# Reordering of the front end, first normalisation and first key/query products across the tensor, vector and scalar queues, with split low-part weight preparation

A Trainium2 kernel in raw Bass, reviewed for correctness before it was run.

## The reference

~~~python
import numpy as np
import jax
import jax.numpy as jnp
def _softmax(x, axis=-1):
    return jax.nn.softmax(x, axis=axis)
def _gelu(x):
    return jax.nn.gelu(x, approximate=True)
def _silu(x):
    return jax.nn.silu(x)
def _sigmoid(x):
    return jax.nn.sigmoid(x)
def _layernorm(x, axis=-1, eps=1e-05):
    m = jnp.mean(x, axis=axis, keepdims=True)
    v = jnp.var(x, axis=axis, keepdims=True)
    return (x - m) / jnp.sqrt(v + eps)
def _scatter_add(tgt, idx, src, axis=0):
    return tgt.at[idx].add(src)
def _segment_sum(src, seg, n):
    return jax.ops.segment_sum(src, seg, n)
kernel_name = 'mk_vit_tower_cls_d1_tok_img768_r4_7d6f1a'
def setup_inputs(seed: int=0):
    np.random.seed(seed)
    _w = jnp.asarray
    def _rec_inputs():
        import jax
        import jax.numpy as jnp
        _rk = jax.random.key(seed)
        x = -9.30917e-05 + 1.0002 * jax.random.normal(jax.random.fold_in(_rk, 1), (16, 3, 96, 96), jnp.float32)
        cls_tok = 0.02 * jax.random.normal(jax.random.fold_in(_rk, 5), (1, 1, 192), jnp.float32)
        return (x, cls_tok)
    x, cls_tok = _rec_inputs()
    def _L0_tok_setup():
        import jax, jax.numpy as jnp
        import numpy as np
        PATCH = 16
        EPS = 1e-05
        def _shift(x, pad_spec):
            l, r, t, b = pad_spec
            H, W = (x.shape[2], x.shape[3])
            xp = jnp.pad(x, ((0, 0), (0, 0), (max(t, 0), max(b, 0)), (max(l, 0), max(r, 0))))
            h0 = -t if t < 0 else 0
            w0 = -l if l < 0 else 0
            return xp[:, :, h0:h0 + H, w0:w0 + W]
        key = jax.random.key(seed)
        k1, k2 = jax.random.split(key)
        B, C, H, Wd = (32, 3, 224, 224)
        patch_dim = PATCH * PATCH * 5 * C
        dim = 192
        x = jax.random.normal(k1, (B, C, H, Wd), dtype=jnp.float32)
        ln_gamma = jnp.ones((patch_dim,), dtype=jnp.float32)
        ln_beta = jnp.zeros((patch_dim,), dtype=jnp.float32)
        W = jax.random.normal(k2, (patch_dim, dim), dtype=jnp.float32) * patch_dim ** (-0.5)
        b = jnp.zeros((dim,), dtype=jnp.float32)
        return {'x': x, 'ln_gamma': ln_gamma, 'ln_beta': ln_beta, 'W': W, 'b': b}
    _L0_tok_all = _L0_tok_setup()
    _L0_tok_in = {k: v for k, v in _L0_tok_all.items() if k in ('ln_gamma', 'ln_beta', 'W', 'b')}
    del _L0_tok_all
    def _L0_attn_setup():
        import jax, jax.numpy as jnp
        import numpy as np
        B, T, D, H, MAX_REL = (4, 512, 192, 12, 128)
        HD = D // H
        key = jax.random.key(seed)
        ks = jax.random.split(key, 10)
        s = 0.02
        return {'x': jax.random.normal(ks[0], (B, T, D), dtype=jnp.float32), 'w_q': jax.random.normal(ks[1], (D, D), dtype=jnp.float32) * s, 'b_q': jnp.zeros((D,), dtype=jnp.float32), 'w_k': jax.random.normal(ks[2], (D, D), dtype=jnp.float32) * s, 'b_k': jnp.zeros((D,), dtype=jnp.float32), 'w_v': jax.random.normal(ks[3], (D, D), dtype=jnp.float32) * s, 'b_v': jnp.zeros((D,), dtype=jnp.float32), 'w_o': jax.random.normal(ks[4], (D, D), dtype=jnp.float32) * s, 'b_o': jnp.zeros((D,), dtype=jnp.float32), 'bias_table': jax.random.normal(ks[5], (2 * MAX_REL + 1, H), dtype=jnp.float32) * s}
    _L0_attn_all = _L0_attn_setup()
    _L0_attn_in = {k: v for k, v in _L0_attn_all.items() if k in ('w_q', 'b_q', 'w_k', 'b_k', 'w_v', 'b_v', 'w_o', 'b_o', 'bias_table')}
    del _L0_attn_all
    def _L0_ffn_setup():
        import jax, jax.numpy as jnp
        import numpy as np
        B, S, D = (4, 256, 192)
        E = 8
        H = 192
        HS = 768
        TOPK_ROUTED = 2
        key = jax.random.key(seed)
        ks = jax.random.split(key, 10)
        w = lambda k, shape: jax.random.normal(k, shape, dtype=jnp.float32) * 0.02
        return {'x': jax.random.normal(ks[0], (B, S, D), dtype=jnp.float32), 'router_w': w(ks[1], (D, E)), 'w_gate': w(ks[2], (E, D, H)), 'w_up': w(ks[3], (E, D, H)), 'w_down': w(ks[4], (E, H, D)), 'ws_gate': w(ks[5], (D, HS)), 'ws_up': w(ks[6], (D, HS)), 'ws_down': w(ks[7], (HS, D)), 'sg_w': w(ks[8], (D, 1)), 'sg_b': jnp.zeros((1,), jnp.float32)}
    _L0_ffn_all = _L0_ffn_setup()
    _L0_ffn_in = {k: v for k, v in _L0_ffn_all.items() if k in ('router_w', 'w_gate', 'w_up', 'w_down', 'ws_gate', 'ws_up', 'ws_down', 'sg_w', 'sg_b')}
    del _L0_ffn_all
    return {'x': x, 'cls_tok': cls_tok, 'L0_tok_ln_gamma': _L0_tok_in['ln_gamma'], 'L0_tok_ln_beta': _L0_tok_in['ln_beta'], 'L0_tok_W': _L0_tok_in['W'], 'L0_tok_b': _L0_tok_in['b'], 'L0_attn_w_q': _L0_attn_in['w_q'], 'L0_attn_b_q': _L0_attn_in['b_q'], 'L0_attn_w_k': _L0_attn_in['w_k'], 'L0_attn_b_k': _L0_attn_in['b_k'], 'L0_attn_w_v': _L0_attn_in['w_v'], 'L0_attn_b_v': _L0_attn_in['b_v'], 'L0_attn_w_o': _L0_attn_in['w_o'], 'L0_attn_b_o': _L0_attn_in['b_o'], 'L0_attn_bias_table': _L0_attn_in['bias_table'], 'L0_ffn_router_w': _L0_ffn_in['router_w'], 'L0_ffn_w_gate': _L0_ffn_in['w_gate'], 'L0_ffn_w_up': _L0_ffn_in['w_up'], 'L0_ffn_w_down': _L0_ffn_in['w_down'], 'L0_ffn_ws_gate': _L0_ffn_in['ws_gate'], 'L0_ffn_ws_up': _L0_ffn_in['ws_up'], 'L0_ffn_ws_down': _L0_ffn_in['ws_down'], 'L0_ffn_sg_w': _L0_ffn_in['sg_w'], 'L0_ffn_sg_b': _L0_ffn_in['sg_b']}
def reference(x, cls_tok, L0_tok_ln_gamma, L0_tok_ln_beta, L0_tok_W, L0_tok_b, L0_attn_w_q, L0_attn_b_q, L0_attn_w_k, L0_attn_b_k, L0_attn_w_v, L0_attn_b_v, L0_attn_w_o, L0_attn_b_o, L0_attn_bias_table, L0_ffn_router_w, L0_ffn_w_gate, L0_ffn_w_up, L0_ffn_w_down, L0_ffn_ws_gate, L0_ffn_ws_up, L0_ffn_ws_down, L0_ffn_sg_w, L0_ffn_sg_b):
    import jax
    import jax.numpy as jnp
    def _L0_tok_ref(x, ln_gamma, ln_beta, W, b):
        import jax, jax.numpy as jnp
        import numpy as np
        PATCH = 16
        EPS = 1e-05
        def _shift(x, pad_spec):
            l, r, t, b = pad_spec
            H, W = (x.shape[2], x.shape[3])
            xp = jnp.pad(x, ((0, 0), (0, 0), (max(t, 0), max(b, 0)), (max(l, 0), max(r, 0))))
            h0 = -t if t < 0 else 0
            w0 = -l if l < 0 else 0
            return xp[:, :, h0:h0 + H, w0:w0 + W]
        shifts = [(1, -1, 0, 0), (-1, 1, 0, 0), (0, 0, 1, -1), (0, 0, -1, 1)]
        xs = jnp.concatenate([x] + [_shift(x, s) for s in shifts], axis=1)
        B, C5, H, Wd = xs.shape
        h, w = (H // PATCH, Wd // PATCH)
        t = xs.reshape(B, C5, h, PATCH, w, PATCH)
        t = t.transpose(0, 2, 4, 3, 5, 1)
        t = t.reshape(B, h * w, PATCH * PATCH * C5)
        mu = jnp.mean(t, axis=-1, keepdims=True)
        var = jnp.var(t, axis=-1, keepdims=True)
        tn = (t - mu) * jax.lax.rsqrt(var + EPS) * ln_gamma + ln_beta
        return jnp.einsum('bnp,pd->bnd', tn, W) + b
    def _L0_attn_ref(x, w_q, b_q, w_k, b_k, w_v, b_v, w_o, b_o, bias_table):
        import jax, jax.numpy as jnp
        import numpy as np
        B, T, D, H, MAX_REL = (4, 512, 192, 12, 128)
        HD = D // H
        Bn, Tn, Dn = x.shape
        max_rel = (bias_table.shape[0] - 1) // 2
        idx = jnp.arange(Tn)[:, None] - jnp.arange(Tn)[None, :]
        idx = jnp.clip(idx, -max_rel, max_rel) + max_rel
        mask = bias_table[idx].mean(-1)
        q = (x @ w_q.T + b_q).reshape(Bn, Tn, H, HD)
        k = (x @ w_k.T + b_k).reshape(Bn, Tn, H, HD)
        v = (x @ w_v.T + b_v).reshape(Bn, Tn, H, HD)
        scale = 1.0 / jnp.sqrt(jnp.asarray(HD, dtype=x.dtype))
        scores = jnp.einsum('bqhd,bkhd->bhqk', q, k) * scale + mask[None, None]
        attn = jax.nn.softmax(scores, axis=-1)
        ctx = jnp.einsum('bhqk,bkhd->bqhd', attn, v).reshape(Bn, Tn, Dn)
        return ctx @ w_o.T + b_o
    def _L0_ffn_ref(x, router_w, w_gate, w_up, w_down, ws_gate, ws_up, ws_down, sg_w, sg_b):
        import jax, jax.numpy as jnp
        import numpy as np
        B, S, D = (4, 256, 192)
        E = 8
        H = 192
        HS = 768
        TOPK_ROUTED = 2
        probs = jax.nn.softmax(x @ router_w, axis=-1)
        gates, idx = jax.lax.top_k(probs, TOPK_ROUTED)
        gates = gates / jnp.sum(gates, axis=-1, keepdims=True)
        n_exp = router_w.shape[1]
        dense_g = jnp.sum(jax.nn.one_hot(idx, n_exp, dtype=x.dtype) * gates[..., None], axis=-2)
        g = jax.nn.silu(jnp.einsum('bsd,edh->bseh', x, w_gate))
        u = jnp.einsum('bsd,edh->bseh', x, w_up)
        expert_out = jnp.einsum('bseh,ehd->bsed', g * u, w_down)
        routed = jnp.einsum('bse,bsed->bsd', dense_g, expert_out)
        shared = jax.nn.silu(x @ ws_gate) * (x @ ws_up) @ ws_down
        alpha = jax.nn.sigmoid(x @ sg_w + sg_b)
        return alpha * shared + (1.0 - alpha) * routed
    h = _L0_tok_ref(x, L0_tok_ln_gamma, L0_tok_ln_beta, L0_tok_W, L0_tok_b)
    h = jnp.concatenate([jnp.broadcast_to(cls_tok, (h.shape[0], 1, h.shape[2])), h], axis=1)
    h = h + _L0_attn_ref(_layernorm(h, axis=-1), L0_attn_w_q, L0_attn_b_q, L0_attn_w_k, L0_attn_b_k, L0_attn_w_v, L0_attn_b_v, L0_attn_w_o, L0_attn_b_o, L0_attn_bias_table)
    h = h + _L0_ffn_ref(_layernorm(h, axis=-1), L0_ffn_router_w, L0_ffn_w_gate, L0_ffn_w_up, L0_ffn_w_down, L0_ffn_ws_gate, L0_ffn_ws_up, L0_ffn_ws_down, L0_ffn_sg_w, L0_ffn_sg_b)
    return h
_drawn_inputs = setup_inputs
def setup_inputs(seed=0):
    import zlib
    import numpy as np
    out = dict(_drawn_inputs(seed))
    spreads = {'L0_tok_ln_gamma': (1.0, 0.2),
     'L0_tok_ln_beta': (0.0, 0.1),
     'L0_tok_b': (0.0, 0.1),
     'L0_attn_b_q': (0.0, 0.8),
     'L0_attn_b_k': (0.0, 0.8),
     'L0_attn_b_v': (0.0, 0.279),
     'L0_attn_b_o': (0.0, 0.1)}
    factors = {'cls_tok': 8.0,
     'L0_attn_w_q': 8.0,
     'L0_attn_w_k': 8.0,
     'L0_attn_w_v': 3.985,
     'L0_attn_bias_table': 8.0,
     'L0_ffn_router_w': 8.0,
     'L0_ffn_w_gate': 8.0,
     'L0_ffn_w_up': 8.0,
     'L0_ffn_w_down': 8.0,
     'L0_ffn_ws_gate': 5.576,
     'L0_ffn_ws_up': 5.551,
     'L0_ffn_ws_down': 5.555,
     'L0_ffn_sg_w': 8.0}
    for name, (base, spread) in spreads.items():
        noise = np.random.default_rng([zlib.crc32(name.encode()), seed]).standard_normal(out[name].shape)
        drawn = base * np.exp(spread * noise) if base else spread * noise
        out[name] = jnp.asarray(drawn.astype(out[name].dtype))
    for name, factor in factors.items():
        out[name] = (out[name] * factor).astype(out[name].dtype)
    return out
~~~

## The kernel before

This version passed the check below.

Parts that the change does not touch are left out, as marked.

~~~python
from contextlib import ExitStack
import concourse.bass as bass
from concourse import mybir
F32 = mybir.dt.float32
F16 = mybir.dt.float16
ALU = mybir.AluOpType
ACT = mybir.ActivationFunctionType
AX = mybir.AxisListType
P = 128
IMAGES, POSITIONS, D = 16, 37, 192
N = IMAGES * POSITIONS
HALF = N // 2
TILES = 5
NPAD = TILES * P
REST = N - 4 * P
PATCH_DIM = 16 * 16 * 15
EPS = 1e-5
INNER, RING, RK = 6, 2, 96
CHUNKS = INNER + RING
SHIFTS = 5
HEADS, HD = 12, 16
GROUPS, LANES = 3, 4
BLOCK = GROUPS * POSITIONS
QROWS = 64 + POSITIONS
PAIRS = IMAGES // 2
HV = HD + 1
VW = GROUPS * HV
VROW = LANES * VW
VTILE, VTILES = 112, 6
VFULL = 2 * VTILE
QC, KC, VC, OC, RC = 0, 384, 768, 960, 1152
AW = RC + 9
QA, KA, QB, KB, VP = 0, 128, 256, 384, 512
RP = VP + RC - VC
PW = RP + 9
CROWS = 97
EXPERTS, HID, SHARED = 8, 192, 768
FT = (SHARED + EXPERTS * HID) // P
ST = SHARED // P
PIECES = 3
PT_ = FT // PIECES
SX, SW, SPIX, SPW, SK, SH, QKS = 64.0, 64.0, 16.0, 256.0, 16.0, 16.0, 64.0
XW = SX * SW
GATE_STEP = 7
STEADY = [(k, m) for m in range(2) for k in range(5)]
FIRST = [(0, 0), (1, 0), (0, 1), (1, 1)] + [(k, m) for k in range(2, 5) for m in range(2)]
LOW_STEPS = (10, 11, 13, 14, 19, 20)
ABUF = 3
CONSTS = 128 + 2 * CHUNKS + 1 + D + GROUPS + EXPERTS
FRONT = 3 * P
NORMS = ((0, range(0, 5), 4), (10, range(0, 3), 9), (10, range(3, 5), 14), (20, range(0, 3), 19),
# ... lines 52 to 62 left out
def vit_kernel(nc, x_inner, x_ring, w_inner, w_ring, gb, consts, j_rev, ind, tok_b, cls, tab,
               aw_a, aw_b, aw_c, f_a, f_b, f_d, gate_rows, out):
    with ExitStack() as ctx:
        def sb(name, shape, dt=F32):
            return ctx.enter_context(nc.sbuf_tensor(name, shape, dt))
        def sem(name):
            return ctx.enter_context(nc.semaphore(name))
        PS = ctx.enter_context(nc.psum_tensor("PS", [P, 8, 512], F32))
# ... lines 71 to 90 left out
        tabs = sb("tabs", [QROWS, POSITIONS, HEADS])
        one = sb("one", [P, 1])
        oneh = sb("oneh", [P, 1], F16)
        xhl = sb("xhl", [P, CHUNKS * NPAD])
# ... lines 95 to 99 left out
        WHC = CHUNKS * (D + 1) // 2
# ... lines 101 to 107 left out
        csum = sb("csum", [P, D])
        small = sb("small", [P, 48, TILES])
        t1 = sb("t1", [P, TILES, D])
        h1 = sb("h1", [P, TILES, D])
# ... lines 112 to 116 left out
        XC = sb("XC", [CROWS, NPAD], F16)
        YC = wring[:, :, :].rearrange("p r d -> p (r d)")[:, 0:NPAD // 2].bitcast(F16)
        XO = sb("XO", [CROWS, P], F16)
        CA, CC = wef[:, 0:NPAD], wef[0:CROWS, NPAD:2 * NPAD]
        awst = sb("awst", [P, 3, AW])
        WAh, WAl, WB = (sb(n, [P, PW], F16) for n in ("WAh", "WAl", "WB"))
        WC = sb("WC", [CROWS, PW], F16)
        kodd = sb("kodd", [P, 1])
        keven = sb("keven", [P, 1])
        KFC = 2 * LANES * 4 * BLOCK
# ... lines 127 to 132 left out
        v_rows = nc.dram_tensor("v_rows_dram", (N, VROW), F32).ap()
        SCOLS = 2 * BLOCK
# ... lines 135 to 137 left out
        PT = xhl[0:BLOCK, 0:PAIRS * LANES * QROWS].rearrange("p (b r q) -> p b r q", b=PAIRS, r=LANES)
        rden = sb("rden", [QROWS, PAIRS // 2, 2 * LANES, GROUPS])
        cn = xs[0:QROWS, 0:PAIRS * 256].rearrange("p (b d) -> p b d", b=PAIRS)
        PC = PT_ * P
# ... lines 142 to 157 left out
        GT = sb("GT", [EXPERTS, NPAD])
# ... lines 159 to 177 left out
        names = """p_sq p_mn p_st p_bw p_cp p_cc p_main p_bias p_ta p_t p_k p_q p_v p_s p_pt p_av p_ct p_wo p_r p_gt p_gu p_dn p_end
                   a_first a_xh a_xsq a_s0 a_bw a_sqr a_cs a_aw a_wh a_sqrt a_hi a_k a_q a_v a_exp a_pth a_chi a_dup a_sig a_gt
                   a_fw a_silu a_ah
                   v_one v_ind v_pad v_aw0 v_kk v_xl v_fold v_ring v_wl v_mr v_awl v_stat v_c v_h v_hn v_lo  v_kb v_sg v_max v_sub
                   v_cn v_rd v_lg v_dif v_gate v_gx v_fw v_hf v_acc v_fin v_al v_bn
                   g_tab g_mk g_one g_vz g_v1 g_rows g_sg g_al""".split()
        S = {n: sem(n) for n in names}
# ... lines 185 to 318 left out
        def _(pe):
# ... lines 320 to 333 left out
            def square_rows(i):
# ... lines 335 to 337 left out
                K = P if i < 3 else RK
                for j in (2 * i, 2 * i + 1):
                    for half in (0, 1):
                        q = 64 * half + 32 * (j % 2)
                        cols = sum_half(half)
                        last = mm(PS[q:q + 32, 6 + half, 0:cols.stop - cols.start], one[0:K, :].to_broadcast([K, 32]),
                                  xsqv[0:K, j, cols], start=(i == 0), stop=(i == 3))
                if i == 3:
                    last.then_inc(S["p_sq"], 1)
            def mean_rows(i):
                if i == 0:
                    pe.wait_ge(S["a_cs"], 1)
                pe.wait_ge(S["a_xh"], i + 1)
                pe.wait_ge(S["v_xl"], i + 1)
                K = P if i < 3 else RK
# ... lines 353 to 362 left out
            def column_sums(i):
                K = P if i < 3 else RK
# ... lines 365 to 380 left out
            def patch(j, t):
                K = P if j < INNER else RK
# ... lines 383 to 394 left out
            def statistics():
# ... lines 396 to 401 left out
                last.then_inc(S["p_st"], 1)
            def column_total():
                pe.wait_ge(S["a_bw"], 1)
                mm(PS[:, 0, 0:D], one[:, :].to_broadcast([P, P]), csparts[:, :], start=True,
                   stop=True).then_inc(S["p_cc"], 1)
            pe.wait_ge(S["v_one"], 1)
# ... lines 408 to 413 left out
            patches(0)
            square_rows(1)
            mean_rows(1)
            beta_rows(2)
            patches(1)
            mean_rows(2)
            patches(2)
            beta_rows(3)
            mean_rows(3)
            square_rows(2)
            square_rows(3)
            weights_ready(3)
            column_sums(3)
            def last_patches(t):
                patch(CHUNKS - 2, t)
                patch(CHUNKS - 1, t).then_inc(S["p_main"], 1)
            def bias(t):
                if t == 0:
                    pe.wait_ge(d_rows, 80)
                if t == 4:
                    pe.wait_ge(S["a_cs"], 2)
                tok = slice(t * P, (t + 1) * P)
                mm(bias_out(t), inds[:, tok], biasrow[:, :],
                   start=(t % 2 == 0), stop=True, skip_group_check=True).then_inc(S["p_bias"], 1)
            for t in (0, 1):
                last_patches(t)
            statistics()
            last_patches(2)
            column_total()
            for t in (0, 1, 2):
                bias(t)
            for t in (3, 4):
                last_patches(t)
            for t in (3, 4):
                bias(t)
            def keep_warm(bank, n):
                for _ in range(n):
                    mm(PS[:, bank, :], WAh[:, 0:P], WAh[:, 0:512], start=True, stop=True)
            pe.wait_ge(S["a_aw"], 3)
            for name, count, n in (("v_stat", 5, 6), ("v_h", 3, 6), ("v_stat", 9, 6), ("v_stat", 10, 4)):
                pe.wait_ge(S[name], count)
                keep_warm(1, n)
            def transpose_first(n, bank, c, t):
                pe.wait_ge(S["v_hn"], TILES * n + t + 1)
                nc.tensor.transpose(PS[:, bank, c * P:(c + 1) * P], hn[:, t, 0:P], ident).then_inc(S["p_ta"], 1)
            def transpose_last(n, bank, c, t):
                pe.wait_ge(S["a_dup"], TILES * n + t + 1)
                nc.tensor.transpose(PS[:, bank, c * P:(c + 1) * P], hn[:, t, P:2 * P], ident).then_inc(S["p_t"], 1)
            def front_transposes(n, banks):
                transpose_first(n, banks[0], 0, 0)
                transpose_first(n, banks[0], 1, 1)
                transpose_last(n, banks[1], 0, 0)
                transpose_first(n, banks[0], 2, 2)
                transpose_last(n, banks[1], 1, 1)
                transpose_last(n, banks[1], 2, 2)
            def rear_transposes(n, bank):
                for t in (3, 4):
                    transpose_first(n, bank, t - 3, t)
                    transpose_last(n, bank, t - 1, t)
            front_transposes(0, (1, 2))
            keep_warm(3, 1)
            def tokens_ready(n, half, k):
                if k in (0, 2):
                    pe.wait_ge(S["a_hi"], 4 * n + 2 * half + (1 if k == 0 else 2))
                if k in (3, 4):
                    pe.wait_ge(S["v_lo"], 4 * n + 2 * half + (1 if k == 3 else 2))
            def kq_pass(f, i):
                q, g, half = kq_product(f)
                if f == 2 and i == 0:
                    pe.wait_ge(S["v_c"], TILES)
                if f == 0 and i in (0, 2, 4):
                    pe.wait_ge(S["a_aw"], 3 + 3 * (i // 2))
                    pe.wait_ge(S["v_awl"], 5 + 5 * (i // 2))
                c0 = ((KA, KB), (QA, QB))[q][g]
                if f in (0, 4):
                    tokens_ready(0, half, i)
                last = mm(PS[:, kq_bank(f), 0:HALF], wparts(c0, c0 + P)[i],
                          xparts(slice(half * HALF, (half + 1) * HALF))[i], start=(i == 0), stop=(i == 4))
                if i == 4:
                    last.then_inc(S["p_q" if q else "p_k"], 1)
            for passes in ((0, 1), (2,), (3,), (4,)):
                for f in range(4):
                    for i in passes:
                        kq_pass(f, i)
            def kq_second(f, passes=range(5)):
                if f in (5, 6) and passes[0] == 0:
                    pe.wait_ge(S["a_v"], f - 3)
                for i in passes:
                    kq_pass(f, i)
            def values(i, passes=range(5)):
                if passes[0] == 0:
                    pe.wait_ge(S["a_aw"], 10)
                    pe.wait_ge(S["v_awl"], 16)
                if passes[-1] == 4:
                    pe.wait_ge(S["a_aw"], 12)
                    pe.wait_ge(S["v_awl"], 18)
                if i >= 3:
                    pe.wait_ge(S["a_hi"], 4)
                    pe.wait_ge(S["v_lo"], 4)
                if i == 3:
# ... lines 514 to 652 left out
            def gu(i, passes=STEADY):
# ... lines 654 to 657 left out
                if i == 1 and passes[0][0] == 0:
                    pe.wait_ge(S["v_h"], 2 * TILES)
                if i >= 3 and passes[0][0] == 0:
                    pe.wait_ge(S["v_hf"], i - 1)
# ... lines 662 to 721 left out
        def _(act):
            A = nc.scalar.activation
            def squares(i):
                act.wait_ge(d_x[i], 16)
                K = P if i < 3 else RK
# ... lines 727 to 729 left out
            def pixels(i):
                act.wait_ge(d_x[i], 16)
                K = P if i < 3 else RK
# ... lines 733 to 741 left out
            act.wait_ge(S["v_one"], 1)
            A(small[:, 47, 0:1], one[:, :], ACT.Sqrt).then_inc(S["a_first"], 1)
            act.wait_ge(d_cst, 16)
            A(wh[:, :, D:D + 1].rearrange("p c o -> p (c o)"), cnt, ACT.Copy).then_inc(S["a_cs"], 1)
            act.wait_ge(d_gb, 16)
            def first_shift(i):
# ... lines 748 to 750 left out
            def weights_high(i):
                K = P if i < 3 else RK
# ... lines 753 to 773 left out
            def queries_keys_high(k):
                W, rows = high_of[k]
                act.wait_ge(d_aw[k], (16, 16, 48)[k])
                for g in (0, 1):
                    A(lane_cols(W[rows], g), head_cols(rows, k, g), ACT.Copy, scale=SW).then_inc(S["a_aw"], 1)
                A(third_packed(W[rows, QB:VP]), third_cols(rows, k), ACT.Copy, scale=SW).then_inc(S["a_aw"], 1)
            def values_high(k):
                W, rows = high_of[k]
                A(W[rows, VP:PW], awst[rows, k, VC:AW], ACT.Copy, scale=SW).then_inc(S["a_aw"], 1)
            queries_keys_high(0)
            queries_keys_high(1)
# ... lines 785 to 792 left out
            act.wait_ge(S["p_cc"], 1)
            A(csum[:, :], PS[:, 0, 0:D], ACT.Copy, scale=1.0 / 32).then_inc(S["a_cs"], 1)
            def ffn_high(p, q):
                if q == 0:
# ... lines 797 to 802 left out
            def root(k):
                row, tiles, ready = NORMS[k]
                act.wait_ge(S["v_stat"], ready)
                A(small[:, row + 1, tiles[0]:tiles[-1] + 1], small[:, row, tiles[0]:tiles[-1] + 1],
                  ACT.Sqrt).then_inc(S["a_sqrt"], 1)
            def high_parts(n, banks, part):
# ... lines 809 to 826 left out
                q, g, half = kq_product(f)
                cols = slice(half * HALF, (half + 1) * HALF)
                act.wait_ge(S["p_q" if q else "p_k"], 2 * half + g + 1)
                if f == 0:
                    act.wait_ge(S["v_kk"], 2)
                if q:
                    A(Q32[:, g, cols], PS[:, kq_bank(f), 0:HALF], ACT.Copy, scale=QKS / XW).then_inc(S["a_q"], 1)
                else:
                    A(K32[:, 0, cols], PS[:, kq_bank(f), 0:HALF], ACT.Copy, scale=keven[:, :])
                    A(K32[:, 1, cols], PS[:, kq_bank(f), 0:HALF], ACT.Copy, scale=kodd[:, :]).then_inc(S["a_k"], 1)
            def values_copy(t):
                act.wait_ge(S["p_v"], (2, 2, 3, 5, 5, 6)[t])
                if t == 0:
                    act.wait_ge(S["g_v1"], 1)
                o = values_bank(t)
                A(vsrc[0:o.shape[0], t, :, :, 0:HD], o.rearrange("p (r g d) -> p g r d", r=LANES, g=GROUPS), ACT.Copy,
                  scale=1.0 / XW).then_inc(S["a_v"], 1)
            root(0)
            for k in range(3):
                values_high(k)
            root(1)
            copies(0, range(3))
            high_parts(0, (1, 2, 1), 0)
            root(2)
            kq_high(0)
            kq_high(2)
            kq_high(3)
            copies(0, (3, 4))
            A(small[:, 46, 0:1], one[:, :], ACT.Exp)
            high_parts(0, (1, 2, 1), 1)
            for t in range(3):
                values_copy(t)
            def exps(u):
                act.wait_ge(S["v_sub"], u + 1)
                if u >= 2:
                    act.wait_ge(S["p_pt"], 2 * u - 2)
                A(prob[:, u % 2], sdif[:, u % 2], ACT.Exp, scale=1.0 / (4 * QKS)).then_inc(S["a_exp"], 1)
            exps(0)
            ffn_high(0, 0)
            kq_high(4)
            kq_high(6)
            ffn_high(0, 1)
            kq_high(7)
            ffn_high(0, 2)
            for t in (3, 4, 5):
                values_copy(t)
            exps(1)
            def ctx_high(i):
                act.wait_ge(S["p_ct"], 2 * i + 2)
                for k, (C, rows) in enumerate(((CA, P), (CC, CROWS))):
                    for pr in (0, 1):
                        last = A(pair_cols(C, 2 * i + pr, rows), pair_queries(context_bank(i), pr, k, rows), ACT.Copy)
                last.then_inc(S["a_chi"], 2)
            def weights_copy(p):
                act.wait_ge(S["p_pt"], p + 1)
                A(PT[:, p].rearrange("p r q -> p (r q)"), PS[0:BLOCK, (0, 7)[p % 2], 0:LANES * QROWS],
# ... lines 883 to 895 left out
            ctx_high(1)
            A(small[:, 46, 0:1], one[:, :], ACT.Sqrt)
            ctx_high(2)
            ctx_high(3)
# ... lines 900 to 902 left out
            root(4)
            A(small[:, 46, 0:1], one[:, :], ACT.Silu)
            def alpha_tanh():
                act.wait_ge(S["v_lg"], 1)
                A(small[:, 31, :], lg[:, :, 8], ACT.Tanh, scale=0.5).then_inc(S["a_sig"], 1)
            def gate_tanh():
                act.wait_ge(S["v_dif"], 1)
                A(small[:, 30, :], small[:, 36, :], ACT.Tanh, scale=0.5).then_inc(S["a_sig"], 1)
            def silu_step(i):
                act.wait_ge(S["p_gu"], i + 1)
# ... lines 913 to 947 left out
        def _(pool):
            G = nc.gpsimd
# ... lines 950 to 1011 left out
        def _(dve):
            V = nc.vector
            V.memset(one[:, :], 1.0)
            V.memset(oneh[:, :], 1.0).then_inc(S["v_one"], 1)
            V.memset(inds[:, :], 0.0).then_inc(S["v_ind"], 1)
# ... lines 1017 to 1030 left out
            def pixels_low(i):
                K = P if i < 3 else RK
# ... lines 1033 to 1037 left out
            def weights_low(i):
                K = P if i < 3 else RK
# ... lines 1040 to 1043 left out
            def fold(i):
                dve.wait_ge(d_w[i], 16)
                for s in range(1, SHIFTS):
                    for j in (2 * i, 2 * i + 1):
                        if s == 1:
                            dve.wait_ge(S["a_s0"], j + 1)
                        else:
                            dve.wait_ge(S["v_fold"], 2 * (SHIFTS - 1) * i + 2 * (s - 2) + j % 2 + 1)
                        V.scalar_tensor_tensor(out=we[:, j, :], in0=slabv[:, s, j, :],
                                               scalar=gbs[:, 0, s * INNER + j:s * INNER + j + 1], in1=we[:, j, :],
                                               op0=ALU.mult, op1=ALU.add).then_inc(S["v_fold"], 1)
            for i in range(3):
                fold(i)
                pixels_low(i)
                weights_low(i)
            dve.wait_ge(d_w[3], 16)
            for j in range(RING):
                V.tensor_scalar(we[0:RK, INNER + j, :], wring[0:RK, j, :], gbs[0:RK, 0, 30 + j:31 + j], None,
                                ALU.mult).then_inc(S["v_ring"], 1)
            pixels_low(3)
            weights_low(3)
            dve.wait_ge(S["p_mn"], 1)
            for half in (0, 1):
                rows = slice(64 * (1 - half), 64 * (1 - half) + 64)
                cols = sum_half(half)
                V.tensor_copy(sumrows[rows, cols], PS[rows, half, 0:cols.stop - cols.start]).then_inc(S["v_mr"], 1)
            low_of = ((WAl, WAh, slice(0, P)), (WB, WB, slice(64, P)), (WC, WC, slice(96, CROWS)))
            def queries_keys_low(k):
                W, hi, rows = low_of[k]
                dve.wait_ge(S["a_aw"], 3 * k + 3)
                for q in (0, 1):
                    for g in (0, 1):
                        V.scalar_tensor_tensor(out=lane_cols(W[rows], g)[:, q], in0=head_cols(rows, k, g)[:, q],
                                               scalar=SW, in1=lane_cols(hi[rows], g)[:, q], op0=ALU.mult,
                                               op1=ALU.subtract).then_inc(S["v_awl"], 1)
                V.scalar_tensor_tensor(out=third_packed(W[rows, QB:VP]), in0=third_cols(rows, k), scalar=SW,
                                       in1=third_packed(hi[rows, QB:VP]), op0=ALU.mult,
                                       op1=ALU.subtract).then_inc(S["v_awl"], 1)
            def values_low(k):
                W, hi, rows = low_of[k]
                dve.wait_ge(S["a_aw"], 10 + k)
                V.scalar_tensor_tensor(out=W[rows, VP:PW], in0=awst[rows, k, VC:AW], scalar=SW, in1=hi[rows, VP:PW],
                                       op0=ALU.mult, op1=ALU.subtract).then_inc(S["v_awl"], 1)
            def ffn_low(p, q):
                Ah, Al, Bw, Dh, Dl = split(p)
                k, m = divmod(q, 2)
                W, hi, st, r0 = (Al, Bw, Dl)[k], (Ah, Bw, Dh)[k], stages(p)[k], (0, 64, 0)[k]
                part = slice(3 * m, 3 * m + 3) if k == 2 else slice(m, m + 1)
                dve.wait_ge(S["a_fw"], 6 * p + q + 1)
                V.scalar_tensor_tensor(out=W[r0:P, part], in0=st[r0:P, part], scalar=SW, in1=hi[r0:P, part],
                                       op0=ALU.mult, op1=ALU.subtract).then_inc(S["v_fw"], 1)
            def up_low_half(m, c):
                _, _, Bw, _, _ = split(0)
                part = (slice(64, P), m, slice(c * PC // 2, (c + 1) * PC // 2))
                dve.wait_ge(S["a_fw"], 3 + m)
                return V.scalar_tensor_tensor(out=Bw[part], in0=stages(0)[1][part], scalar=SW, in1=Bw[part],
                                              op0=ALU.mult, op1=ALU.subtract)
            for k in range(3):
                queries_keys_low(k)
            stat = [0]
            def step(instruction):
                instruction.then_inc(S["v_stat"], 1)
                stat[0] += 1
                dve.wait_ge(S["v_stat"], stat[0])
            def rsqrt(k, scale=1.0):
                row, tiles, ready = NORMS[k]
                v, sd, r, a, b, rs, o = (small[:, row + i, tiles[0]:tiles[-1] + 1] for i in (0, 1, 2, 3, 4, 5, 9))
                assert stat[0] == ready
                dve.wait_ge(S["a_sqrt"], k + 1)
                step(V.reciprocal(r, sd))
                if scale == 1.0:
                    rs = r
                else:
                    V.tensor_scalar(rs, r, scale, None, ALU.mult)
                step(V.tensor_tensor(a, r, r, ALU.mult))
                step(V.scalar_tensor_tensor(out=b, in0=a, scalar=-0.5, in1=v, op0=ALU.mult, op1=ALU.mult))
                step(V.scalar_tensor_tensor(out=o, in0=b, scalar=1.5, in1=rs, op0=ALU.add, op1=ALU.mult))
            nmean, nsq = small[:, 6, :], small[:, 7, :]
            def centred(t):
                dve.wait_ge(S["p_main"], (2, 2, 3, 5, 5)[t])
                V.scalar_tensor_tensor(out=t1[:, t, :], in0=csum[:, :], scalar=small[:, 6, t:t + 1],
                                       in1=patch_out(t), op0=ALU.mult,
                                       op1=ALU.add).then_inc(S["v_c"], 1)
            dve.wait_ge(S["p_st"], 1)
            sums = PS[:, 1, 0:2 * TILES].rearrange("p (t k) -> p k t", k=2)
            step(V.tensor_scalar(nmean, sums[:, 0], -1.0 / (32 * PATCH_DIM), None, ALU.mult))
            step(V.scalar_tensor_tensor(out=nsq, in0=nmean, scalar=-1.0 / SPIX ** 2, in1=nmean, op0=ALU.mult,
                                        op1=ALU.mult))
            step(V.scalar_tensor_tensor(out=small[:, 3, :], in0=sums[:, 1], scalar=1.0 / (32 * PATCH_DIM), in1=nsq,
                                        op0=ALU.mult, op1=ALU.add))
            step(V.tensor_scalar(small[:, 0, :], small[:, 3, :], 0.0, EPS, ALU.max, ALU.add))
            dve.wait_ge(S["a_cs"], 2)
            for t in (0, 1):
                centred(t)
            rsqrt(0, 1.0 / (SPIX * SPW))
            bn = [0]
            def sums_of(n, tiles):
                src = (h1, h2)[n]
                for t in tiles:
                    dve.wait_ge(S["v_h"], TILES * n + t + 1)
                    V.bn_stats(bst[:, t, :], src[:, t, :]).then_inc(S["v_bn"], 1)
                    bn[0] += 1
            def residual(n, op, tiles):
                for t in tiles:
                    op(t).then_inc(S["v_h"], 1)
                sums_of(n, tiles)
            def variances(k):
                row, tiles, _ = NORMS[k]
                dve.wait_ge(S["v_bn"], bn[0])
                for t in tiles:
                    V.bn_aggr(mv[:, t, :], bst[:, t, :]).then_inc(S["v_bn"], 1)
                bn[0] += len(tiles)
                dve.wait_ge(S["v_bn"], bn[0])
                step(V.tensor_scalar(small[:, row, tiles[0]:tiles[-1] + 1], mv[:, tiles[0]:tiles[-1] + 1, 1], EPS, None,
                                     ALU.add))
            def normed(n, tiles):
                src, row = (h1, h2)[n], 10 * (n + 1)
                for t in tiles:
                    V.tensor_scalar(hn[:, t, 0:D], src[:, t, :], mv[:, t, 0:1], small[:, row + 9, t:t + 1],
                                    ALU.subtract, ALU.mult).then_inc(S["v_hn"], 1)
            def low_parts(n, banks, part):
                a, b = ((PS[:, banks[0], 0:FRONT], PS[0:64, banks[1], 0:FRONT]) if part == 0 else
                        (PS[:, banks[2], 0:2 * P], PS[0:64, banks[2], 2 * P:4 * P]))
                cols = slice(0, FRONT) if part == 0 else slice(FRONT, NPAD)
                for k, (dst, src, hi) in enumerate(((XAl[:, cols], a, XAh[:, cols]),
                                                     ((XC, YC)[n][0:64, cols], b, XB[0:64, cols]))):
                    dve.wait_ge(S["a_hi"], 4 * n + (k + 1 if part == 0 else 4))
                    V.scalar_tensor_tensor(out=dst, in0=src, scalar=SX, in1=hi, op0=ALU.mult,
                                           op1=ALU.subtract).then_inc(S["v_lo"], 1)
            def add_patches(t):
                dve.wait_ge(S["v_c"], t + 1)
                dve.wait_ge(S["p_bias"], (2, 2, 4, 4, 5)[t])
                return V.scalar_tensor_tensor(
                    out=h1[:, t, :], in0=t1[:, t, :], scalar=small[:, 9, t:t + 1],
                    in1=bias_out(t), op0=ALU.mult, op1=ALU.add)
            centred(2)
            residual(0, add_patches, (0, 1, 2))
            variances(1)
            values_low(0)
            rsqrt(1)
            normed(0, range(3))
            for t in (3, 4):
                centred(t)
            for t in (3, 4):
                add_patches(t).then_inc(S["v_h"], 1)
            def keys_third(f):
                _, _, half = kq_product(f)
                dve.wait_ge(S["p_k"], 2 * half + 2)
                V.tensor_scalar(K32[:, 2, half * HALF:(half + 1) * HALF], PS[:, kq_bank(f), 0:HALF], 0.5 / XW, None,
                                ALU.mult).then_inc(S["v_kb"], 1)
            low_parts(0, (1, 2, 1), 0)
            sums_of(0, (3, 4))
            variances(2)
            keys_third(1)
            rsqrt(2)
            normed(0, (3, 4))
            values_low(1)
            values_low(2)
            def differences(u):
                dve.wait_ge(S["p_s"], u + 1)
                s = PS[0:QROWS, 3:7, 0:SCOLS].rearrange("p r (h k) -> p r h k", k=POSITIONS)
                V.tensor_reduce(mx[:, u % 2], s, AX.X, ALU.max).then_inc(S["v_max"], 1)
                dve.wait_ge(S["v_max"], u + 1)
                if u >= 2:
                    dve.wait_ge(S["a_exp"], u - 1)
                V.tensor_tensor(sdif[:, u % 2].rearrange("p r (h k) -> p r h k", k=POSITIONS), s,
                                mx[:, u % 2].unsqueeze(3).to_broadcast([QROWS, LANES, 6, POSITIONS]),
                                ALU.subtract).then_inc(S["v_sub"], 1)
            def normalise(i):
                dve.wait_ge(S["p_av"], 2 * i + 2)
                o = PS[0:QROWS, 1 + i % 2, 0:2 * LANES * VW].rearrange("p (r g c) -> p r g c", r=2 * LANES,
                                                                              g=GROUPS)
                V.reciprocal(rden[:, i], o[:, :, :, HD]).then_inc(S["v_rd"], 1)
                dve.wait_ge(S["v_rd"], i + 1)
                V.tensor_tensor(cn[:, 2 * i:2 * i + 2, 0:D].rearrange("p k (r g d) -> p k r g d", r=LANES, g=GROUPS),
                                o[:, :, :, 0:HD].rearrange("p (k r) g d -> p k r g d", k=2),
                                rden[:, i].rearrange("p (k r) g -> p k r g", k=2).unsqueeze(4).to_broadcast(
                                    [QROWS, 2, LANES, GROUPS, HD]), ALU.mult).then_inc(S["v_cn"], 2)
            differences(0)
            low_parts(0, (1, 2, 1), 1)
            keys_third(5)
            ffn_low(0, 0)
            differences(1)
            ffn_low(0, 1)
            up_low_half(0, 0)
            differences(2)
            normalise(0)
            up_low_half(0, 1).then_inc(S["v_fw"], 1)
            differences(3)
            ffn_low(0, 3)
            normalise(1)
            normalise(2)
            for q in (4, 5):
                ffn_low(0, q)
            def add_attention(t):
                dve.wait_ge(S["p_wo"], t + 1)
                return V.scalar_tensor_tensor(
                    out=h2[:, t, :], in0=attention_out(t),
                    scalar=1.0, in1=h1[:, t, :], op0=ALU.mult, op1=ALU.add)
            normalise(3)
            for t in range(3):
                residual(1, add_attention, (t,))
            variances(3)
            V.memset(ah[:, :, N:NPAD], 0.0)
            V.memset(al[:, :, N:NPAD], 0.0).then_inc(S["v_pad"], 1)
            rsqrt(3)
            dve.wait_ge(S["p_t"], TILES)
            normed(1, range(3))
            for t in (3, 4):
                residual(1, add_attention, (t,))
            low_parts(1, (0, 1, 2), 0)
            variances(4)
            rsqrt(4)
            normed(1, (3, 4))
            gate = [0]
            def gstep(instruction):
                instruction.then_inc(S["v_gate"], 1)
                gate[0] += 1
                dve.wait_ge(S["v_gate"], gate[0])
            def over8(v):
                return v.unsqueeze(2).to_broadcast([P, TILES, 8])
            m1, s1, m2, s2, dif, both = (small[:, i, :] for i in (32, 33, 34, 35, 36, 37))
            l8 = lg[:, :, 0:8]
            rank = cst_rank[:, :].unsqueeze(1).to_broadcast([P, TILES, 8])
            def choose_first():
                dve.wait_ge(S["p_r"], 1)
                V.tensor_scalar(lg[:, :, :], PS[:, 7, 0:9 * TILES].rearrange("p (t e) -> p t e", t=TILES), 1.0 / XW,
                                None, ALU.mult).then_inc(S["v_lg"], 1)
                dve.wait_ge(S["v_lg"], 1)
                gstep(V.tensor_reduce(m1, l8, AX.X, ALU.max))
                gstep(V.tensor_tensor(g8[:, 2], l8, over8(m1), ALU.is_equal))
                gstep(V.tensor_tensor(g8[:, 3], g8[:, 2], rank, ALU.mult))
                gstep(V.tensor_reduce(s1, g8[:, 3], AX.X, ALU.max))
                gstep(V.tensor_tensor(g8[:, 4], rank, over8(s1), ALU.is_equal))
            def second_largest():
                gstep(V.scalar_tensor_tensor(out=g8[:, 5], in0=g8[:, 4], scalar=-3e38, in1=l8, op0=ALU.mult,
                                             op1=ALU.add))
                gstep(V.tensor_reduce(m2, g8[:, 5], AX.X, ALU.max))
                V.tensor_tensor(dif, m1, m2, ALU.subtract).then_inc(S["v_dif"], 1)
# ... lines 1283 to 1287 left out
            def gate_split():
                dve.wait_ge(S["a_sig"], 1)
                V.tensor_scalar(small[:, 38, :], small[:, 31, :], 0.5 / (SH * SW), 0.5 / (SH * SW), ALU.mult,
                                ALU.add).then_inc(S["v_gate"], 1)
                gate[0] += 1
                gstep(V.tensor_scalar(both, small[:, 31, :], -0.25, 0.25, ALU.mult, ALU.add))
            def gate_values():
                dve.wait_ge(S["a_sig"], 2)
                gstep(V.tensor_tensor(small[:, 40, :], small[:, 30, :], both, ALU.mult))
                V.tensor_tensor(small[:, 42, :], both, small[:, 40, :], ALU.add).then_inc(S["v_gate"], 1)
                gate[0] += 1
                gstep(V.tensor_tensor(small[:, 43, :], both, small[:, 40, :], ALU.subtract))
                V.tensor_tensor(g8[:, 9], g8[:, 4], over8(small[:, 42, :]), ALU.mult).then_inc(S["v_gate"], 1)
                gate[0] += 1
                gstep(V.tensor_tensor(g8[:, 10], g8[:, 8], over8(small[:, 43, :]), ALU.mult))
                V.tensor_tensor(Gf[:, :, :], g8[:, 9], g8[:, 10], ALU.add).then_inc(S["v_gx"], 1)
            def product(i):
# ... lines 1305 to 1327 left out
            product(1)
            low_parts(1, (0, 1, 2), 1)
            for i in range(2, 2 * FT):
                product(i)
# ... lines 1332 to 1343 left out
                if i == 2 * ST + 3:
                    dve.wait_ge(S["p_dn"], ST)
                    for t in range(TILES):
                        V.scalar_tensor_tensor(out=acc[:, t, :], in0=PS[:, t // 2, D * (t % 2):D * (t % 2) + D],
                                               scalar=small[:, 38, t:t + 1], in1=h2[:, t, :], op0=ALU.mult,
                                               op1=ALU.add).then_inc(S["v_acc"], 1)
            dve.wait_ge(S["a_ah"], 2 * FT)
# ... lines 1351 to 1376 left out
def _layouts(x, cls_tok, L0_tok_ln_gamma, L0_tok_ln_beta, L0_tok_W, L0_tok_b, L0_attn_w_q, L0_attn_b_q, L0_attn_w_k,
# ... lines 1378 to 1402 left out
    consts = np.concatenate([
        np.eye(P), cnt, np.where(rows % 32 < HD, 0, -SK / XW)[:, None], np.tile(own, (1, LANES)),
# ... lines 1405 to 1434 left out
def kernel(**inputs):
# ... lines 1436 to 1440 left out
    for name, a in _layouts(**{k: _np.asarray(v) for k, v in inputs.items()}).items():
        a = _np.ascontiguousarray(a)
        arrays[f"in_{name}_dram"] = a
        aps[name] = nc.dram_tensor(f"in_{name}_dram", a.shape, mybir.dt.from_np(a.dtype), kind="ExternalInput").ap()
    out = nc.dram_tensor("out_0_dram", (N, D), F32, kind="ExternalOutput").ap()
    gate_rows = nc.dram_tensor("gate_rows_dram", (EXPERTS, N), F32).ap()
# ... lines 1447 to 1450 left out
~~~

## The change

The edit shortens the path from patch embedding to the first key and query products. The column total is issued before the last chunks of tile 2, and warm-up matmuls are trimmed. Low-half weight work is split so the vector engine can start on the lanes early and finish the last third later. The front tokens' low parts now precede the residual of tiles 3 and 4, the Exp table load moves ahead of two copies, and the waits on `v_awl` are renumbered to match.

~~~diff
--- before.py
+++ after.py
@@ -437,10 +437,10 @@
                    start=(t % 2 == 0), stop=True, skip_group_check=True).then_inc(S["p_bias"], 1)
             for t in (0, 1):
                 last_patches(t)
             statistics()
+            column_total()
             last_patches(2)
-            column_total()
             for t in (0, 1, 2):
                 bias(t)
             for t in (3, 4):
                 last_patches(t)
@@ -449,9 +449,9 @@
             def keep_warm(bank, n):
                 for _ in range(n):
                     mm(PS[:, bank, :], WAh[:, 0:P], WAh[:, 0:512], start=True, stop=True)
             pe.wait_ge(S["a_aw"], 3)
-            for name, count, n in (("v_stat", 5, 6), ("v_h", 3, 6), ("v_stat", 9, 6), ("v_stat", 10, 4)):
+            for name, count, n in (("v_stat", 5, 5), ("v_h", 3, 4), ("v_stat", 9, 4), ("v_stat", 10, 2)):
                 pe.wait_ge(S[name], count)
                 keep_warm(1, n)
             def transpose_first(n, bank, c, t):
                 pe.wait_ge(S["v_hn"], TILES * n + t + 1)
@@ -468,8 +468,9 @@
                 transpose_last(n, banks[1], 2, 2)
             def rear_transposes(n, bank):
                 for t in (3, 4):
                     transpose_first(n, bank, t - 3, t)
+                for t in (3, 4):
                     transpose_last(n, bank, t - 1, t)
             front_transposes(0, (1, 2))
             keep_warm(3, 1)
             def tokens_ready(n, half, k):
@@ -482,9 +483,9 @@
                 if f == 2 and i == 0:
                     pe.wait_ge(S["v_c"], TILES)
                 if f == 0 and i in (0, 2, 4):
                     pe.wait_ge(S["a_aw"], 3 + 3 * (i // 2))
-                    pe.wait_ge(S["v_awl"], 5 + 5 * (i // 2))
+                    pe.wait_ge(S["v_awl"], (5, 10, 16)[i // 2])
                 c0 = ((KA, KB), (QA, QB))[q][g]
                 if f in (0, 4):
                     tokens_ready(0, half, i)
                 last = mm(PS[:, kq_bank(f), 0:HALF], wparts(c0, c0 + P)[i],
@@ -850,10 +851,10 @@
             root(2)
             kq_high(0)
             kq_high(2)
             kq_high(3)
+            A(small[:, 46, 0:1], one[:, :], ACT.Exp)
             copies(0, (3, 4))
-            A(small[:, 46, 0:1], one[:, :], ACT.Exp)
             high_parts(0, (1, 2, 1), 1)
             for t in range(3):
                 values_copy(t)
             def exps(u):
@@ -1067,16 +1068,19 @@
                 rows = slice(64 * (1 - half), 64 * (1 - half) + 64)
                 cols = sum_half(half)
                 V.tensor_copy(sumrows[rows, cols], PS[rows, half, 0:cols.stop - cols.start]).then_inc(S["v_mr"], 1)
             low_of = ((WAl, WAh, slice(0, P)), (WB, WB, slice(64, P)), (WC, WC, slice(96, CROWS)))
-            def queries_keys_low(k):
+            def lanes_low(k):
                 W, hi, rows = low_of[k]
-                dve.wait_ge(S["a_aw"], 3 * k + 3)
+                dve.wait_ge(S["a_aw"], 3 * k + 2)
                 for q in (0, 1):
                     for g in (0, 1):
                         V.scalar_tensor_tensor(out=lane_cols(W[rows], g)[:, q], in0=head_cols(rows, k, g)[:, q],
                                                scalar=SW, in1=lane_cols(hi[rows], g)[:, q], op0=ALU.mult,
                                                op1=ALU.subtract).then_inc(S["v_awl"], 1)
+            def thirds_low(k):
+                W, hi, rows = low_of[k]
+                dve.wait_ge(S["a_aw"], 3 * k + 3)
                 V.scalar_tensor_tensor(out=third_packed(W[rows, QB:VP]), in0=third_cols(rows, k), scalar=SW,
                                        in1=third_packed(hi[rows, QB:VP]), op0=ALU.mult,
                                        op1=ALU.subtract).then_inc(S["v_awl"], 1)
             def values_low(k):
@@ -1097,10 +1101,12 @@
                 part = (slice(64, P), m, slice(c * PC // 2, (c + 1) * PC // 2))
                 dve.wait_ge(S["a_fw"], 3 + m)
                 return V.scalar_tensor_tensor(out=Bw[part], in0=stages(0)[1][part], scalar=SW, in1=Bw[part],
                                               op0=ALU.mult, op1=ALU.subtract)
-            for k in range(3):
-                queries_keys_low(k)
+            for k in range(2):
+                lanes_low(k)
+                thirds_low(k)
+            lanes_low(2)
             stat = [0]
             def step(instruction):
                 instruction.then_inc(S["v_stat"], 1)
                 stat[0] += 1
@@ -1119,8 +1125,10 @@
                 step(V.scalar_tensor_tensor(out=b, in0=a, scalar=-0.5, in1=v, op0=ALU.mult, op1=ALU.mult))
                 step(V.scalar_tensor_tensor(out=o, in0=b, scalar=1.5, in1=rs, op0=ALU.add, op1=ALU.mult))
             nmean, nsq = small[:, 6, :], small[:, 7, :]
             def centred(t):
+                if t == 0:
+                    dve.wait_ge(S["a_cs"], 2)
                 dve.wait_ge(S["p_main"], (2, 2, 3, 5, 5)[t])
                 V.scalar_tensor_tensor(out=t1[:, t, :], in0=csum[:, :], scalar=small[:, 6, t:t + 1],
                                        in1=patch_out(t), op0=ALU.mult,
                                        op1=ALU.add).then_inc(S["v_c"], 1)
@@ -1131,12 +1139,11 @@
                                         op1=ALU.mult))
             step(V.scalar_tensor_tensor(out=small[:, 3, :], in0=sums[:, 1], scalar=1.0 / (32 * PATCH_DIM), in1=nsq,
                                         op0=ALU.mult, op1=ALU.add))
             step(V.tensor_scalar(small[:, 0, :], small[:, 3, :], 0.0, EPS, ALU.max, ALU.add))
-            dve.wait_ge(S["a_cs"], 2)
-            for t in (0, 1):
-                centred(t)
+            centred(0)
             rsqrt(0, 1.0 / (SPIX * SPW))
+            centred(1)
             bn = [0]
             def sums_of(n, tiles):
                 src = (h1, h2)[n]
                 for t in tiles:
@@ -1183,16 +1190,17 @@
             rsqrt(1)
             normed(0, range(3))
             for t in (3, 4):
                 centred(t)
+            low_parts(0, (1, 2, 1), 0)
+            thirds_low(2)
             for t in (3, 4):
                 add_patches(t).then_inc(S["v_h"], 1)
             def keys_third(f):
                 _, _, half = kq_product(f)
                 dve.wait_ge(S["p_k"], 2 * half + 2)
                 V.tensor_scalar(K32[:, 2, half * HALF:(half + 1) * HALF], PS[:, kq_bank(f), 0:HALF], 0.5 / XW, None,
                                 ALU.mult).then_inc(S["v_kb"], 1)
-            low_parts(0, (1, 2, 1), 0)
             sums_of(0, (3, 4))
             variances(2)
             keys_third(1)
             rsqrt(2)
@@ -1250,10 +1258,10 @@
             dve.wait_ge(S["p_t"], TILES)
             normed(1, range(3))
             for t in (3, 4):
                 residual(1, add_attention, (t,))
+            variances(4)
             low_parts(1, (0, 1, 2), 0)
-            variances(4)
             rsqrt(4)
             normed(1, (3, 4))
             gate = [0]
             def gstep(instruction):
~~~

## The check

The check is the build for the chip, then a run in the instruction-level simulator with its race detector on. The run must end, and the outputs must be finite and agree with the reference within bounds. The ways it can end:

A. it passes
B. a data race: two accesses to the same memory (SBUF, PSUM or DRAM) that nothing orders, a PSUM bank conflict among them
C. a semaphore race: a wait that different increments can meet, or an increment or clear that is not ordered with a wait and can change what the wait sees
D. deadlock or hang: instructions wait on each other for ever, whether the build finds the cycle, the simulator stops, or the run times out
E. NaN or inf turns up in an output or on the way
F. wrong values: finite, but they differ from the reference by more than the check allows
G. a read of memory that was never written or still holds another tile's data, or an access out of bounds
H. the build refuses the kernel: no space, an operand or instruction that the hardware rules do not allow, or a check of the builder such as low-precision accumulation
I. the chip stops the program with an error

## The review, before the run

Several helper bodies and call sites are not shown, so bank numbers below are inferred from the visible waits.

**`v_awl` counts.** The new vector order is lanes 0 (4), thirds 0 (5), lanes 1 (9), thirds 1 (10), lanes 2 (14), `values_low(0)` (15), `thirds_low(2)` (16), `values_low(1)` (17), `values_low(2)` (18). `kq_pass` waits `(5, 10, 16)[i // 2]`, which covers WAl, WB and WC in turn. `values` waits for 16 and 18, so its weights are ready. Safe.

**`lanes_low` waiting for `3 * k + 2`.** It may overlap the scalar engine's third copy. Lanes appear to fill QA/KA (columns 0:256), and the third fills `QB:VP` (256:512). The column ranges are disjoint, even in the in-place WB and WC cases. Safe.

**`v_stat` counts.** Statistics give 4, `rsqrt(0)` reaches 8, `variances(1)` 9, `rsqrt(1)` 13, `variances(2)` 14, `rsqrt(2)` 18, `variances(3)` 19, `rsqrt(3)` 23, `variances(4)` 24. Visible NORMS entries and the assertion agree. Keep-warm writes bank 1 after count 5, when `sums` has been read.

**`column_total` earlier.** It needs `a_bw` and overwrites bank 0. `statistics` consumes `sumrows`, so the bank 0 mean rows should already be copied. Nothing visible makes `a_bw` depend on tile 2.

**`centred(1)` after `rsqrt(0)`.** `v_c` still counts tiles in order, and `add_patches` waits for it. Safe.

**`rear_transposes`.** `p_ta` and `p_t` keep their tile order, and the last instruction is unchanged. A reader waiting for the final `p_t` still sees all four. Safe.

**Deadlock.** `low_parts(0, (1, 2, 1), 0)` needs `a_hi` 1 and 2. These come from the front transposes, which need only `v_hn` 3 and the copies. `thirds_low(2)` needs `a_aw` 9. `keys_third(1)` needs `p_k` 2, which needs `v_lo` 2, `v_awl` 16 and `v_c` 5, all earlier in the vector queue. No cycle found.

**Exp move and `variances(4)` move.** These are same-queue reorderings with no new consumer.

**Least trusted: PSUM banks still read by `add_patches(3)` and `add_patches(4)`.** Both read `bias_out(t)`. `bias(4)` waits `a_cs` 2, so it sits in bank 0, which held the csum. The `p_bias` waits `(2, 2, 4, 4, 5)` put tiles 2 and 3 together in another bank, probably 7.

Before the change these reads came before `low_parts(0, ..., 0)`. A tensor-queue wait on `v_lo` 1 or 2 therefore also proved them finished. Now `low_parts` and `thirds_low(2)` both come first, so neither `v_lo` 2 nor `v_awl` 16 proves it.

The next writers after the first key/query loop are the value products. Bank 1 is needed by the rear transposes. The four key/query outputs need four banks (296 columns each). Those cannot be 0, 1, 2 or the bias(2,3) bank, because their first passes wait only for `a_aw` 3, `v_awl` 5, `a_hi` and `v_c`. That leaves bank 2, bank 0 and the bias(2,3) bank. `values_copy` waits `(2, 2, 3, ...)`, so value tiles 0–2 take two of these three. At least one is a bank that `add_patches(3)` or `add_patches(4)` reads.

`values` has a split form. With `passes[0] == 0` it waits only for `a_aw` 10 and `v_awl` 16; 18 is required only when `passes[-1] == 4`. The split makes sense if passes 0 and 1 run as filler before the rear transposes. In that case a tensor write to bank 0 or 7 is unordered against the vector read. The PSUM page of the Trainium skill says two engines on one bank and quadrant collide even at disjoint columns.

The hazard closes if every value product follows `rear_transposes` (`v_hn` 4 and 5) or a hidden `v_h` wait exists. No visible line shows either.

**Numerics.** Operands and formulas are unchanged.

Chances: A 0.37, B 0.51, C 0.02, D 0.04, E 0.01, F 0.03, G 0.01, H 0.01, I 0.00.

Forecast: B

## The result

The version failed with a data race.

~~~text
PsumBankConflict: PSUM bank conflict (core 0): PE WRITE(PS) and the earlier DVE READ(PS) both use PSUM bank 7, partitions 0-31, and nothing orders them: the earlier instruction is DVE instruction #102 and engine PE is only synchronized with DVE instructions through #101. Two engines may not access one 2048-byte PSUM bank within the same 32-partition quadrant at the same time, reads included and whether or not their bytes overlap (here partitions 0-127 on DVE and 0-111 on PE): the bank is one single-ported RAM per partition and the hardware does not arbitrate. On trn2 the NEFF runs to completion and NRT reports TRAINIUM_NC_ERROR_TYPE_PSUM_COLLISION (NRT_EXEC_COMPLETED_WITH_ERR, code 1004), a colliding read can return corrupted data and a colliding Activation or DVE write is mostly dropped; measured for every pairing of a PE write, an Activation read or write and a DVE read or write in one block, clean across quadrants and across banks. Order the two with a semaphore wait, or put them on different banks. (neuron-cc's scheduler fences such pairs, in a pass concourse does not run; Tile serializes the accesses to each PSUM bank.)
Prior Instruction I-2490 : DVE TensorScalarPtr wait:S[p_bias]>=4 out=[dt.float32@h1_set+576:[[960, 128], [1, 192]]] in=[dt.float32@t1_set+576:[[960, 128], [1, 192]], dt.float32@small_set+48:[[240, 128], [1, 1]], dt.float32@PS_set+3776:[[4096, 128], [1, 192]]] op0=AluOpType.mult reverse0=False op1=AluOpType.add reverse1=False apply_transpose=False is_tensor_scalar_addr=False is_scalar_tensor_tensor=True is_tensor_tensor_scan=False negate_second_output=False  update:S[v_h]++1
Current Instruction I-497 :  PE Matmult wait:S[v_awl]>=16 out=[dt.float32@PS_set+3584:[[4096, 112], [1, 192]]] in=[dt.float16@WAh_set+512:[[905, 128], [1, 192]], dt.float16@XAh_set:[[640, 128], [1, 112]]] start_tensor_calc=True stop_tensor_calc=False tile_size=(128, 128) tile_position=(0, 0) 
~~~

## The repair

A later version passed the same check. Against the failing version:

~~~diff
--- before.py
+++ after.py
@@ -496,18 +496,20 @@
                 for f in range(4):
                     for i in passes:
                         kq_pass(f, i)
             def kq_second(f, passes=range(5)):
                 if f in (5, 6) and passes[0] == 0:
                     pe.wait_ge(S["a_v"], f - 3)
                 for i in passes:
                     kq_pass(f, i)
             def values(i, passes=range(5)):
+                if i in (0, 2):
+                    pe.wait_ge(S["v_h"], 4 + i // 2)
                 if passes[0] == 0:
                     pe.wait_ge(S["a_aw"], 10)
                     pe.wait_ge(S["v_awl"], 16)
                 if passes[-1] == 4:
                     pe.wait_ge(S["a_aw"], 12)
                     pe.wait_ge(S["v_awl"], 18)
                 if i >= 3:
                     pe.wait_ge(S["a_hi"], 4)
                     pe.wait_ge(S["v_lo"], 4)
~~~

## Why

The two accesses in the message can be placed from its offsets.

- **The earlier read.** The output `h1_set+576` is tile 3, since 3 × 192 = 576. `small_set+48` is `small[:, 9, 3:4]`, since 9 × 5 + 3 = 48. The wait `S[p_bias]>=4` is entry 3 of `(2, 2, 4, 4, 5)`. This is `add_patches(3)`, and its input `PS_set+3776` is 7 × 512 + 192: `bias_out(3)`, in bank 7.
- **The later write.** `PS_set+3584` is 7 × 512, the start of bank 7. It covers 112 partitions (`VTILE`) and 192 columns. Its weights start at `WAh_set+512`, which is `VP`, and its tokens at column 0 of `XAh`. This is the first matmul of value tile 0.

The columns are disjoint, but the bank and all four quadrants are shared.

**What ordered them before.** The vector queue ran `add_patches(3)`, `add_patches(4)`, and only then `low_parts(0, (1, 2, 1), 0)`. The key/query loop waits for `v_lo` 1 and 2 at `f == 0`, `i` 3 and 4, through `tokens_ready`. Those two increments came after both reads, so that wait also proved that bank 7 was free. No wait was written for that purpose.

**What the change did.** It moved `low_parts(0, (1, 2, 1), 0)` above the `add_patches` loop and put `thirds_low(2)` between the two. The `v_awl` count at `thirds_low(2)` is 4 + 1 + 4 + 1 + 4 + 1 (`values_low(0)`) + 1 = 16.

Both `v_lo` 2 and `v_awl` 16 now come before `add_patches(3)`. The wait `v_c` at `TILES` is met by `centred(4)`, which is earlier still. The strongest wait the tensor queue has made is therefore `v_awl` 16. This fits the tool's numbers: vector instruction #101 is `thirds_low(2)`, and #102, directly after it, is `add_patches(3)`.

The message also shows that this value product runs before the transposes of tiles 3 and 4. Those wait for `v_hn` 4, which `normed(0, (3, 4))` raises after #102, so they would have supplied the order.

**The repair.** It adds two lines to `values`: `if i in (0, 2):` and `pe.wait_ge(S["v_h"], 4 + i // 2)`. `v_h` reaches 3 after tiles 0 to 2, 4 when `add_patches(3)` completes and 5 when `add_patches(4)` completes.

- `values(0)` now waits for 4, exactly the increment on #102. This cures the reported pair: the read has finished before the write may start.
- `values(2)` waits for 5. It appears to guard the same kind of pair for tile 4's bias. The run stopped at the first conflict, so no run shows that second pair failing. `bias(4)` waiting for `a_cs` 2 suggests bank 0.

Tile 1 got no wait of its own in the version that passed; the `p_v` waits `(2, 2, 3, 5, 5, 6)` suggest that it shares tile 0's bank and follows it. The repair has no other lines. The earlier column total, the shorter warm-up, the Exp move and the earlier `variances(4)` stayed as they were in the version that passed, and none of them changes which vector increments come before `add_patches(3)`.

Moving `thirds_low(2)` below the `add_patches` loop would also put `v_awl` 16 after both reads, at the price of delaying the last key/query passes (not run).

## On a chip

It could do harm on a chip. The PSUM page of the Trainium skill reports that a tensor write and a vector read of one bank and quadrant raise a collision error even on disjoint columns, with colliding reads mostly returning wrong data, which here could corrupt `h1` of tile 3. Whether the two would meet in time on a given run is not shown; nothing in the code kept them apart.

## The review in hindsight

The review forecast B, and the failing pair is one of those it suspected. The deciding step was asking what the old `v_lo` wait had proved besides its own data: "Now `low_parts` and `thirds_low(2)` both come first, so neither `v_lo` 2 nor `v_awl` 16 proves it." The count of `thirds_low(2)` as 16 made that exact, and the tool's #101 and #102 agree with it.

It put the bias of tiles 2 and 3 in one bank from the `p_bias` waits, "probably 7", and the message confirms bank 7 for tile 3. The main open point was whether value products run before the rear transposes. The call lines that settle this are left out, so the 0.37 kept for a pass reflects a real gap.

One entry was thinner than its verdict. "`centred(1)` after `rsqrt(0)`" was closed on `v_c` alone, although that instruction also reads PSUM and had moved later, past an increment (`v_stat` 5) that the tensor queue waits on. The repaired version passed with that move in place, so no harm came of it.

## What to carry to other kernels

When an instruction is moved earlier in one engine's queue, list every wait on its semaphore and ask which other instructions that wait used to prove finished. A reader of a PSUM bank may have been protected only because a later, unrelated increment sat behind it. Check the next writer of each such bank by bank and quadrant, not by column. Tie the reuse to the reader's own increment, as the repair does with `v_h`.
